# A change to a kernel

A Trainium2 kernel in raw Bass. Each change is traced through the code before it is run; then its result is given, and at the end why.

## The inputs

From the reference program:

~~~python
kernel_name = 'mk_vit_tower_d1_tok_img768_r4_ab8a28'
~~~

The reference program's inputs, by name, type and shape:

~~~text
x: float32 [64, 3, 128, 128]
L0_tok_patch_w: float32 [192, 3, 16, 16]
L0_tok_patch_b: float32 [192]
L0_tok_ln_g: float32 [192]
L0_tok_ln_b: float32 [192]
L0_tok_qkv_w: float32 [192, 576]
L0_tok_qkv_b: float32 [576]
L0_tok_proj_w: float32 [192, 192]
L0_tok_proj_b: float32 [192]
L0_tok_ff1_w: float32 [192, 768]
L0_tok_ff1_b: float32 [768]
L0_tok_ff2_w: float32 [768, 192]
L0_tok_ff2_b: float32 [192]
L0_attn_in_proj_weight: float32 [576, 192]
L0_attn_in_proj_bias: float32 [576]
L0_attn_logit_scale: float32 [12, 1, 1]
L0_attn_head_scale: float32 [12, 1, 1]
L0_attn_out_w: float32 [192, 192]
L0_attn_out_b: float32 [192]
L0_ffn_wq: float32 [192, 192]
L0_ffn_bq: float32 [192]
L0_ffn_wk: float32 [192, 192]
L0_ffn_bk: float32 [192]
L0_ffn_wv: float32 [192, 192]
L0_ffn_bv: float32 [192]
L0_ffn_wo: float32 [192, 192]
L0_ffn_bo: float32 [192]
L0_ffn_ln1_g: float32 [192]
L0_ffn_ln1_b: float32 [192]
L0_ffn_ln2_g: float32 [192]
L0_ffn_ln2_b: float32 [192]
L0_ffn_fc1_w: float32 [768, 192]
L0_ffn_fc1_b: float32 [768]
L0_ffn_fc2_w: float32 [192, 768]
L0_ffn_fc2_b: float32 [192]
L0_ffn_r_ln_g: float32 [192]
L0_ffn_r_ln_b: float32 [192]
L0_ffn_r_in_w: float32 [128, 192]
L0_ffn_r_in_b: float32 [128]
L0_ffn_r_o1_w: float32 [128, 256]
L0_ffn_r_o1_b: float32 [128]
L0_ffn_r_o2_w: float32 [64, 128]
L0_ffn_r_o2_b: float32 [64]
L0_ffn_r_o3_w: float32 [4, 64]
L0_ffn_r_o3_b: float32 [4]
L0_ffn_lra_down: float32 [3, 64, 192]
L0_ffn_lra_up: float32 [3, 192, 64]
~~~

## The kernel

This version passes the check below. Parts that the changes do not touch are left out, as marked.

~~~python
from contextlib import ExitStack
import numpy as np
import concourse.bass as bass
from concourse import mybir
F32 = mybir.dt.float32
ALU = mybir.AluOpType
ACT = mybir.ActivationFunctionType
AX = mybir.AxisListType.X
IMAGES, SEQ, DIM, HEADS, MLP = 64, 64, 192, 12, 768
PATCH, CHANNELS = 16, 3
FEATS = CHANNELS * PATCH * PATCH
P = 128
HALF = DIM // 2
HD = DIM // HEADS
HH = HEADS // 2
TOKENS = IMAGES * SEQ
GROUP = 512
TILES = GROUP // P
GROUPS = TOKENS // GROUP
KP = FEATS // P
KM = MLP // P
PART = 256
PARTS = TOKENS // PART
UNITS = 2 * TOKENS // P
UPP = 2 * PART // P
UPG = 8
# ... lines 27 to 31 left out
NORM_MIN2 = 1e-24
def sweep(engine, turns, lags, body):
    for i in range(lags + 1):
        body(i, lambda lag, i=i: 0 <= i - lag < turns)
    with engine.Fori(lags + 1, turns) as i:
# ... lines 37 to 42 stand in the diff
    engine.wait_ge(sem, value)
def waits(engine, *pairs):
    values = [v for _, v in pairs]
    for v in values:
        if not isinstance(v, int):
            engine.compute_val(v)
    for (sem, _), value in zip(pairs, values):
        wait(engine, sem, value)
class Memory:
# ... lines 52 to 57 left out
    def sb(self, name, shape):
        return self.ctx.enter_context(self.nc.sbuf_tensor(f"{self.phase}_{name}", shape, F32))
    def ps(self, name, shape=(P, 512)):
        return self.ctx.enter_context(self.nc.psum_tensor(f"{self.phase}_{name}", list(shape), F32))
    def sem(self, name):
        self.held.append(self.nc.alloc_semaphore(f"{self.phase}_{name}"))
        return self.held[-1]
    def sems(self, name, n):
        return [self.sem(f"{name}{i}") for i in range(n)]
def load_weights(nc, mem, w, ins):
    done = {k: mem.sem(f"loaded_{k}") for k in ("patch", "ff", "tok", "cos", "ffn")}
    counts = dict.fromkeys(done, 0)
    plan = {k: [] for k in done}
    def take(which, dst, src):
        plan[which].append((dst, src))
        counts[which] += 16
    def chunked(which, name, key, rows, chunks, cols, bias=None):
# ... lines 75 to 107 left out
    chunked("ffn", "ffn_proj", "ffn_proj_w", HALF, 2, DIM, "ffn_bo")
    chunked("ffn", "fc2", "fc2_w", P, KM, DIM)
    spread("ffn", "fc2_b", "ffn_fc2_b", DIM)
    chunked("ffn", "r_o1", "r_o1_w", RHD, 2, RHD)
    column("ffn", "r_o1_b", "ffn_r_o1_b", RHD, 1)
    plain("ffn", "r_o2", "r_o2_w", RHD, RH2)
    column("ffn", "r_o2_b", "ffn_r_o2_b", RH2, 1)
    w["r_o3"] = mem.sb("r_o3", [RH2 + 1, 2 * BITS])
    take("ffn", w["r_o3"][0:RH2, :], ins["r_o3_w"])
    take("ffn", w["r_o3"][RH2:RH2 + 1, :], ins["ffn_r_o3_b"].rearrange("(a n) -> a n", a=1))
    chunked("ffn", "lra_down", "lra_down", HALF, 2, RANK3)
    chunked("ffn", "lra_up", "lra_up", HALF, 2, DIM)
    for name in ("r_ln_g", "r_ln_b", "ln1_g", "ln1_b", "ln2_g", "ln2_b"):
        column("ffn", name, "ffn_" + name, HALF, 2)
    w["fold_bias"] = mem.sb("fold_bias", [1, RHD + 3 * DIM + MLP])
    for at, key, n in ((0, "ffn_r_in_b", RHD), (RHD, "ffn_qkv_b", 3 * DIM), (RHD + 3 * DIM, "ffn_fc1_b", MLP)):
        take("ffn", w["fold_bias"][0:1, at:at + n], ins[key].rearrange("(a n) -> a n", a=1))
    w["done"], w["counts"], w["plan"] = done, counts, plan
def start_loads(engine, w, which):
    for dst, src in w["plan"][which]:
        engine.dma_start(dst, src).then_inc(w["done"][which], 16)
# ... lines 129 to 134 left out
def span(n, size):
    return slice(n * size, (n + 1) * size)
# ... lines 137 to 143 stand in the diff
        vare = mem.sb("vare", [P, TILES])
        power = mem.sb("power", [P, TILES])
# ... lines 146 to 150 left out
        xT = mem.sb("xT", [HALF + 1, 2, GROUP])
        hT = mem.sb("hT", [P, KM, GROUP])
        yT = mem.sb("yT", [HALF, 2, GROUP])
        ps_patch = [mem.ps(f"ps_patch{i}") for i in range(2)]
# ... lines 155 to 161 stand in the diff
        evacuated = mem.sem("evacuated")
        counted = mem.sem("counted")
# ... lines 164 to 174 left out
        y_ready = mem.sem("y_ready")
        x1_stored = mem.sem("x1_stored")
        y_stored = mem.sem("y_stored")
        with nc.Block() as block:
# ... lines 179 to 190 stand in the diff
                        sp.dma_start(x1_dram[i - 1], x1[:, :, :]).then_inc(x1_stored, 16)
# ... lines 192 to 205 stand in the diff
                            wait(pe, xt_ready, 2 * (i - 2) + c + 1 if not (isinstance(i, int) and i < 2) else 0)
                            for t in range(TILES):
# ... lines 208 to 218 stand in the diff
                        wait(pe, xt_ready, 2 * i)
                        for k in range(KM):
                            wait(pe, gelued, KM * (i - 1) + k - 1)
                            layer(pe, ps_h[k % 2][:, :], [w["ff1"][0:HALF, 0, span(k, P)], w["ff1"][0:HALF + 1, 1, span(k, P)]],
                                  halves(xT, slice(0, GROUP))).then_inc(hidden, 1)
                        for m in range(2):
                            wait(pe, y_ready, 2 * (i - 1) + m - 1)
                            for k in range(KM):
                                if m == 0:
                                    wait(pe, gelued, KM * (i - 1) + k + 1)
# ... lines 229 to 239 stand in the diff
                            act.activation(hT[:, k, :], ps_h[k % 2][:, :], ACT.Gelu_apprx_tanh).then_inc(gelued, 1)
                        for m in range(2):
                            wait(act, y_summed, 2 * (i - 1) + m + 1)
# ... lines 243 to 249 stand in the diff
                pool.wait_ge(w["done"]["patch"], w["counts"]["patch"])
# ... lines 251 to 257 stand in the diff
                        for t in range(TILES):
                            wait(pool, normed, TILES * i + t + 1)
                            pool.tensor_tensor(xg[:, t, :], xn[:, t, :], w["ln_g"][:, :], ALU.mult).then_inc(gained, 1)
                        wait(pool, x1_stored, 16 * i)
                        wait(pool, turned, 2 * i)
# ... lines 263 to 274 stand in the diff
                            wait(dve, hidden, KM * (i - 1))
                            dve.tensor_copy(xT[0:HALF, c, :], ps_t[c][0:HALF, :]).then_inc(xt_ready, 1)
                    if active(0):
                        for t in range(TILES):
                            wait(dve, patched, TILES * i + t + 1)
                            dve.tensor_tensor(xr[:, t, :], ps_patch[t % 2][:, 0:DIM], w["patch_b"][:, :], ALU.add).then_inc(evacuated, 1)
                            wait(dve, evacuated, TILES * i + t + 1)
                            dve.bn_stats(stats[:, t, :], xr[:, t, :]).then_inc(counted, 1)
                            dve.drain()
                            dve.bn_aggr(mv[:, t, :], stats[:, t, :]).then_inc(measured, 1)
                        wait(dve, measured, TILES * i + TILES)
                        dve.tensor_scalar(vare[:, :], mv[:, :, 1], EPS, None, ALU.add).then_inc(varied, 1)
                        wait(dve, rooted, i + 1)
                        wait(dve, gained, TILES * i)
# ... lines 289 to 301 stand in the diff
    score_scale = 1.0 if cos else float(HD) ** -0.5
    Q0, K0, V0 = 0, DIM, 2 * DIM
    with ExitStack() as ctx:
        mem = Memory(nc, ctx, kind)
        xT = mem.sb("xT", [HALF + 1, 2, 2, PART])
        qkT = mem.sb("qkT", [P, 2, 4, PART])
        kmask = mem.sb("kmask", [P, 2, 2, HH, PART])
        vblk = mem.sb("vblk", [P, 2, 4, HH, 2 * HD])
# ... lines 310 to 315 left out
        if cos:
            square = mem.sb("square", [P, 2, 2 * DIM])
# ... lines 318 to 324 stand in the diff
            qkn = mem.sb("qkn", [P, 2, 2 * DIM])
        else:
# ... lines 327 to 332 left out
        ps_x = [mem.ps(f"ps_x{i}") for i in range(2)]
        ps_r = mem.ps("ps_r")
        ps_v = ps_r if cos else ps_x[0]
        const_set = mem.sem("const_set")
        x_loaded = mem.sems("x_loaded", 2)
        v_mm, v_ready = mem.sem("v_mm"), mem.sem("v_ready")
        kmask_loaded = mem.sems("kmask_loaded", 2)
# ... lines 340 to 350 left out
        if cos:
            qk_mm = mem.sem("qk_mm")
# ... lines 353 to 364 stand in the diff
            projected = mem.sem("projected")
            out_ready = mem.sem("out_ready")
            res_loaded = mem.sems("res_loaded", 2)
            stored = mem.sems("stored", 2)
        def part(i, u, lag):
            q, r = divmod(u - lag, UPP)
            return 2 * i + q, q % 2, i + q // 2, r
        def run(engine, step, peeled=0):
            turns = UNITS // UPG
            for i in range(2):
                for u in range(UPG):
                    step(i, u, lambda lag, i=i, u=u: 0 <= i * UPG + u - lag < UNITS)
            with engine.Fori(2, turns - peeled) as i:
                for u in range(UPG):
                    step(i, u, lambda lag: True)
            for i in range(turns - peeled, turns + 2):
                for u in range(UPG):
                    step(i, u, lambda lag, i=i, u=u: 0 <= i * UPG + u - lag < UNITS)
        with nc.Block() as block:
            @block.sync
            def _(sp):
# ... lines 386 to 395 left out
                sp.wait_ge(const_set, 5)
# ... lines 397 to 419 left out
            def _(pe):
                pe.wait_ge(*loaded)
                pe.wait_ge(const_set, 5)
# ... lines 423 to 429 left out
                def step(i, u, active):
                    if active(L_S):
                        n, (j, par, before, r) = UPG * i + (u - L_S), part(i, u, L_S)
                        c, t, ring = r % 2, r // 2, (u - L_S) % 2
                        if r == 0:
                            wait(pe, kmask_loaded[par], 16 * HH * (before + 1))
# ... lines 436 to 451 left out
                    j, par, before, r = part(i, u, 0)
                    if active(0) and cos and r == 0:
                        wait(pe, x_loaded[par], 16 * (before + 1))
                        for t in range(2):
                            wait(pe, qk_ready, 2 * (j - 1) + t + 1 if not (isinstance(j, int) and j == 0) else 0)
                            layer(pe, ps_x[t][:, 0:2 * DIM], [xT[0:HALF, par, 0, span(t, P)], xT[0:HALF + 1, par, 1, span(t, P)]],
                                  [qkv_w[0:HALF, 0, 0:2 * DIM], qkv_w[0:HALF + 1, 1, 0:2 * DIM]]).then_inc(qk_mm, 1)
                    if active(0) and cos and r == 2:
                        for t in range(2):
                            wait(pe, qkn_ready, 2 * j + t + 1)
# ... lines 462 to 464 left out
                    if active(0) and not cos and r == 0:
                        wait(pe, x_loaded[par], 16 * (before + 1))
# ... lines 467 to 471 left out
                    j, par, before, r = part(i, u, L_V)
                    if active(L_V) and r == 0:
                        if cos:
                            wait(pe, v_ready, j)
                        else:
                            wait(pe, k_ready, min(j + 2, PARTS) if isinstance(j, int) else j + 2)
                        for a in range(4):
                            for odd in range(2):
                                c0 = V0 + odd * HALF
                                last = layer(pe, ps_v[span(odd, SEQ), span(a, HALF)],
                                             [xT[0:HALF, par, 0, span(a, SEQ)], xT[0:HALF + 1, par, 1, span(a, SEQ)]],
                                             [qkv_w[0:HALF, 0, c0:c0 + HALF], qkv_w[0:HALF + 1, 1, c0:c0 + HALF]])
                        last.then_inc(v_mm, 1)
                    if active(L_PV):
                        n, (j, par, before, r) = UPG * i + (u - L_PV), part(i, u, L_PV)
# ... lines 487 to 492 left out
                        for a in range(2):
                            for b in range(3):
                                last = pe.matmul(ps_o[span(b, 2 * HD), c * P + a * SEQ:c * P + (a + 1) * SEQ],
                                                 vblk[:, par, 2 * t + a, 3 * c + b, :], probsT[:, ring, b, span(a, SEQ)],
                                                 start=True, stop=True)
                        last.then_inc(mixed, 1)
                    if not cos and active(L_PROJ):
                        j, par, before, r = part(i, u, L_PROJ)
# ... lines 501 to 508 left out
            def _(act):
                if cos:
# ... lines 511 to 516 stand in the diff
                        wait(act, mixed, n - 1)
                        act.activation(probsT[:, ring, :, :].rearrange("p b q -> p (b q)"), ps_pt[ring][:, 0:3 * P],
                                       ACT.Copy).then_inc(pt_ready, 1)
                    if active(L_S):
                        n = UPG * i + (u - L_S)
                        wait(act, shift_done, n + 1)
                        wait(act, turned, n - 3)
                        act.activation(probs[:, (u - L_S) % 4, :, :], shifted[:, (u - L_S) % 2, :, :], ACT.Exp,
                                       scale=score_scale).then_inc(exped, 1)
                    j, par, before, r = part(i, u, 0)
                    if active(0) and not cos and r == 1:
                        wait(act, q_mm, j + 1)
# ... lines 529 to 539 stand in the diff
                            if t == 0:
                                wait(act, scored, UPP * (j - 1))
                                wait(act, kmask_loaded[par], 16 * HH * before)
                            act.activation(qkT[0:HALF, par, :, span(t, P)],
                                           ps_x[t][0:HALF, :].rearrange("p (c t) -> p c t", c=4), ACT.Copy).then_inc(qk_ready, 1)
                run(act, step)
            @block.gpsimd
# ... lines 547 to 566 stand in the diff
                        pool.tensor_tensor(probs[:, ring, :, :], probs[:, ring, :, :],
                                           rtotal[:, ring % 2, :].unsqueeze(2).to_broadcast([P, HH, SEQ]),
                                           ALU.mult).then_inc(weighted, 1)
                run(pool, step)
            @block.vector
            def _(dve):
                dve.memset(xT[HALF:HALF + 1, :, :, :], 1.0).then_inc(const_set, 1)
                dve.memset(qkT[HALF:P, :, :, :], 0.0).then_inc(const_set, 1)
                if not cos:
                    dve.memset(oT[HALF:HALF + 1, :, :, :], 1.0)
                dve.memset(vblk[:, :, :, :, :], 0.0).then_inc(const_set, 1)
                if cos:
# ... lines 579 to 584 stand in the diff
                    if active(L_PV + 1) and r % 2:
                        t = r // 2
                        wait(dve, mixed, UPP * j + 2 * t + 2)
# ... lines 588 to 593 left out
                    if not cos:
                        j, par, before, r = part(i, u, L_PROJ + 1)
                        if active(L_PROJ + 1) and r % 2:
                            t = r // 2
                            wait(dve, projected, 2 * j + t + 1)
                            wait(dve, res_loaded[par], 16 * (before + 1))
                            wait(dve, stored[par], 16 * before)
                            if kind == "tok":
                                dve.tensor_tensor(outb[:, par, t, :], ps_r[:, 0:DIM], res[:, par, t, :], ALU.add).then_inc(out_ready, 1)
                            else:
                                dve.scalar_tensor_tensor(outb[:, par, t, :], ps_r[:, 0:DIM], res[:, par, t, DIM:DIM + 1],
                                                         res[:, par, t, 0:DIM], ALU.mult, ALU.add).then_inc(out_ready, 1)
# ... lines 606 to 612 stand in the diff
                                              qk_scale[:, t, :].unsqueeze(2).to_broadcast([P, 2 * HEADS, HD]),
                                              ALU.mult).then_inc(qkn_ready, 1)
                    if active(L_S):
                        n, ring = UPG * i + (u - L_S), (u - L_S) % 2
                        scores = ps_s[ring][:, 0:HH * SEQ].rearrange("p (h k) -> p h k", k=SEQ)
                        wait(dve, scored, n + 1)
                        dve.tensor_reduce(rowmax[:, ring, :], scores, AX, ALU.max).then_inc(maxed, 1)
                        wait(dve, maxed, n + 1)
                        wait(dve, exped, n - 1)
                        dve.tensor_tensor(shifted[:, ring, :, :], scores,
                                          rowmax[:, ring, :].unsqueeze(2).to_broadcast([P, HH, SEQ]), ALU.subtract).then_inc(shift_done, 1)
                    if active(L_SUM):
                        n, ring = UPG * i + (u - L_SUM), (u - L_SUM) % 2
                        wait(dve, exped, n + 1)
                        dve.tensor_reduce(total[:, ring, :], probs[:, (u - L_SUM) % 4, :, :], AX, ALU.add).then_inc(summed, 1)
                        wait(dve, summed, n + 1)
# ... lines 629 to 642 stand in the diff
                        dve.tensor_copy(qkT[0:HALF, par, 2:4, :],
                                        ps_x[0][0:HALF, :].rearrange("p (c t) -> p c t", c=2)).then_inc(k_ready, 1)
                    j, par, before, r = part(i, u, L_V)
                    if active(L_V) and r == 0:
                        wait(dve, v_mm, j + 1)
                        wait(dve, mixed, UPP * (j - 1))
                        for odd in range(2):
                            last = dve.tensor_copy(vblk[span(odd, SEQ), par, :, :, span(odd, HD)],
                                                   ps_v[span(odd, SEQ), 0:4 * HALF].rearrange("p (a b d) -> p a b d", a=4, d=HD))
                        last.then_inc(v_ready, 1)
                run(dve, step)
def mlp_phase(nc, w, x2_dram, h_dram, big):
    with ExitStack() as ctx:
        mem = Memory(nc, ctx, "mlp")
        x2 = mem.sb("x2", [P, TILES, DIM])
        x2b = mem.sb("x2b", [P, TILES, DIM])
        xT = mem.sb("xT", [HALF + 1, 2, GROUP])
        hT = mem.sb("hT", [P, KM, GROUP])
# ... lines 661 to 664 left out
        power = mem.sb("power", [P, TILES])
# ... lines 666 to 671 left out
        const_set = mem.sem("const_set")
# ... lines 673 to 686 left out
        with nc.Block() as block:
            @block.sync
            def _(sp):
                def turn(i, active):
                    if active(0):
                        waits(sp, (biased, i), (turned, 2 * i))
                        sp.dma_start(x2[:, :, :], x2_dram[i]).then_inc(x2_loaded, 16)
                    if active(1):
                        wait(sp, added, TILES * i)
                        sp.dma_start(h_dram[i - 1], h[:, :, :]).then_inc(h_stored, 16)
                sweep(sp, GROUPS, 2, turn)
                sp.wait_ge(h_stored, 16 * GROUPS)
            @block.tensor
            def _(pe):
                pe.wait_ge(const_set, 2)
                def turn(i, active):
                    if active(1):
                        wait(pe, xt_ready, 2 * i)
                        for k in range(KM):
                            wait(pe, gelued, KM * (i - 1) + k - 1)
                            layer(pe, ps_h[k % 2][:, :], [w["ff1"][0:HALF, 0, span(k, P)], w["ff1"][0:HALF + 1, 1, span(k, P)]],
                                  halves(xT, slice(0, GROUP))).then_inc(hidden, 1)
                    if active(2):
                        wait(pe, normed, i - 1)
                        for c in range(2):
                            wait(pe, u_ready, 2 * (i - 3) + c + 1 if not (isinstance(i, int) and i < 3) else 0)
# ... lines 713 to 715 left out
                    if active(0):
                        wait(pe, x2_loaded, 16 * (i + 1))
                        for c in range(2):
                            wait(pe, xt_ready, 2 * (i - 1) + c + 1 if not (isinstance(i, int) and i < 1) else 0)
# ... lines 720 to 730 left out
            def _(act):
                def turn(i, active):
                    if active(1):
                        for k in range(KM):
                            wait(act, hidden, KM * (i - 1) + k + 1)
                            wait(act, summed, TILES * (i - 1))
                            act.activation(hT[:, k, :], ps_h[k % 2][:, :], ACT.Gelu_apprx_tanh).then_inc(gelued, 1)
                    if active(2):
                        for c in range(2):
                            wait(act, u_turned, 2 * (i - 2) + c + 1)
                            columns = big[0:HALF, c, :].rearrange("p (n b) -> p b n", b=IMAGES)
                            act.activation(columns[:, bass.ds(8 * (i - 2), 8), :],
                                           ps_u[c][0:HALF, :].rearrange("p (b n) -> p b n", n=SEQ), ACT.Copy).then_inc(u_ready, 1)
                sweep(act, GROUPS, 2, turn)
            @block.gpsimd
            def _(pool):
                pool.memset(power[:, :], -0.5).then_inc(const_set, 1)
                pool.wait_ge(const_set, 2)
                def turn(i, active):
                    if active(1):
                        wait(pool, x2_loaded, 16 * i)
                        wait(pool, added, TILES * (i - 1))
                        pool.tensor_tensor(x2b[:, :, :], x2[:, :, :],
                                           w["ff2_b"][:, :].unsqueeze(1).to_broadcast([P, TILES, DIM]), ALU.add).then_inc(biased, 1)
                        wait(pool, varied, i)
                        pool.tensor_tensor(rstd[:, :], vare[:, :], power[:, :], ALU.pow).then_inc(rooted, 1)
                sweep(pool, GROUPS, 2, turn)
            @block.vector
            def _(dve):
                dve.memset(xT[HALF:HALF + 1, :, :], 1.0).then_inc(const_set, 1)
                def turn(i, active):
# ... lines 762 to 766 left out
                    if active(1):
                        wait(dve, biased, i)
                        wait(dve, h_stored, 16 * (i - 1))
                        for t in range(TILES):
                            n = TILES * (i - 1) + t + 1
                            wait(dve, summed, n)
                            dve.tensor_tensor(h[:, t, :], ps_f[t % 2][:, 0:DIM], x2b[:, t, :], ALU.add).then_inc(added, 1)
# ... lines 774 to 778 left out
                        dve.tensor_scalar(vare[:, :], mv[:, :, 1], EPS, None, ALU.add).then_inc(varied, 1)
# ... lines 780 to 786 left out
def fold_phase(nc, w):
    jobs = (("r_in", "r_ln", RHD, 0), ("ffn_qkv", "ln1", 3 * DIM, RHD), ("fc1", "ln2", MLP, RHD + 3 * DIM))
    pieces = [(name, norm, a, min(a + 512, n), at) for name, norm, n, at in jobs for a in range(0, n, 512)]
    with ExitStack() as ctx:
        mem = Memory(nc, ctx, "fold")
# ... lines 792 to 795 left out
        scaled = mem.sem("scaled")
        placed = mem.sem("placed")
        with nc.Block() as block:
            @block.tensor
            def _(pe):
                pe.wait_ge(w["done"]["ffn"], w["counts"]["ffn"])
                for (name, norm, a, b, at), bank in zip(pieces, banks):
                    raw = w[name + "_raw"]
                    layer(pe, bank[0:1, 0:b - a], [w[norm + "_b"][:, c:c + 1] for c in range(2)],
                          [raw[:, c, a:b] for c in range(2)]).then_inc(shifted, 1)
            @block.vector
            def _(dve):
                dve.wait_ge(w["done"]["ffn"], w["counts"]["ffn"])
                dve.wait_ge(w["done"]["cos"], w["counts"]["cos"])
                for name, norm, n, at in jobs:
                    for c in range(2):
                        dve.tensor_scalar(w[name][0:HALF, c, :], w[name + "_raw"][:, c, :], w[norm + "_g"][:, c:c + 1], None,
                                          ALU.mult).then_inc(scaled, 1)
                for c in range(2):
                    dve.tensor_scalar(w["cos_proj"][0:HALF, c, :], w["cos_proj"][0:HALF, c, :], w["head_scale"][:, c:c + 1], None,
                                      ALU.mult).then_inc(scaled, 1)
                for n, (name, norm, a, b, at) in enumerate(pieces):
                    dve.wait_ge(shifted, n + 1)
                    dve.tensor_tensor(bias_row[0:1, at + a:at + b], banks[n][0:1, 0:b - a], w["fold_bias"][0:1, at + a:at + b],
                                      ALU.add).then_inc(rowed, 1)
                dve.wait_ge(scaled, 2 * len(jobs) + 2)
# ... lines 822 to 827 left out
def router_phase(nc, w, big, h_dram, h4_dram, z_dram, bits_dram, zn_dram):
    with ExitStack() as ctx:
        mem = Memory(nc, ctx, "router")
# ... lines 831 to 836 left out
        power = mem.sb("power", [P, TILES])
# ... lines 838 to 857 left out
        const_set = mem.sem("const_set")
# ... lines 859 to 879 left out
        with nc.Block() as block:
            @block.sync
            def _(sp):
                def turn(i, active):
                    if active(0):
                        wait(sp, added, TILES * i)
                        sp.dma_start(h[:, :, :], h_dram[i]).then_inc(h_loaded, 16)
                    if active(1):
                        wait(sp, added, TILES * i)
                        sp.dma_start(h4_dram[i - 1], h4[:, :, :]).then_inc(h4_stored, 16)
                        wait(sp, z_ready, TILES * i)
                        sp.dma_start(z_dram[i - 1], z[:, :, :]).then_inc(z_stored, 16)
                    if active(2):
                        wait(sp, znt_ready, 2 * (i - 1))
                        for a in range(2):
                            sp.dma_start(zn_dram[2 * (i - 2) + a], znT[0:HALF, :, span(a, PART)]).then_inc(zn_stored, 16)
                    if active(3):
                        wait(sp, route_step, RS * (i - 2))
                        sp.dma_start(bits_dram[i - 3], route[:, :, :]).then_inc(bits_stored, 16)
                sweep(sp, GROUPS, 3, turn)
                sp.wait_ge(h4_stored, 16 * GROUPS)
                sp.wait_ge(z_stored, 16 * GROUPS)
                sp.wait_ge(zn_stored, 32 * GROUPS)
                sp.wait_ge(bits_stored, 16 * GROUPS)
            @block.tensor
            def _(pe):
                pe.wait_ge(const_set, 5)
                def turn(i, active):
                    if active(3):
                        wait(pe, mean_ready, i - 2)
                        wait(pe, h1_ready, i - 3)
                        layer(pe, ps_1[:, :].rearrange("p (b n) -> p b n", n=SEQ), [w["r_o1"][:, 0, :], w["r_o1"][:, 1, :]],
                              [eT[:, :].rearrange("p (b n) -> p b n", n=SEQ),
                               emean[:, :].unsqueeze(2).to_broadcast([P, 8, SEQ])]).then_inc(h1_mm, 1)
# ... lines 914 to 923 left out
                    if active(2):
                        wait(pe, zn_ready, i - 1)
                        for c in range(2):
                            wait(pe, znt_ready, 2 * (i - 3) + c + 1 if not (isinstance(i, int) and i < 3) else 0)
# ... lines 928 to 936 left out
                    if active(2):
                        wait(pe, znt_ready, 2 * (i - 1))
                        wait(pe, e_ready, i - 2)
                        layer(pe, ps_e[:, :], [w["r_in"][0:HALF, 0, :], w["r_in"][0:HALF + 1, 1, :]],
                              halves(znT, slice(0, GROUP))).then_inc(e_mm, 1)
                sweep(pe, GROUPS, 3, turn)
            @block.scalar
            def _(act):
                def turn(i, active):
                    if active(3):
                        wait(act, h1_mm, i - 2)
                        wait(act, h2_mm, i - 3)
                        act.activation(h1[:, :], ps_1[:, :], ACT.Gelu, bias=w["r_o1_b"][:, 0:1]).then_inc(h1_ready, 1)
                    if active(0):
                        wait(act, projected, TILES * i)
                        for c in range(2):
                            columns = big[0:HALF, c, :].rearrange("p (n b) -> p b n", b=IMAGES)
                            act.activation(oT[0:HALF, c, :].rearrange("p (b n) -> p b n", n=SEQ), columns[:, bass.ds(8 * i, 8), :],
                                           ACT.Copy).then_inc(o_ready, 1)
                    if active(3):
                        wait(act, h2_mm, i - 2)
                        wait(act, l_mm, i - 3)
                        act.activation(h2[0:RH2, :], ps_2[0:RH2, :], ACT.Gelu, bias=w["r_o2_b"][:, 0:1]).then_inc(h2_ready, 1)
                    if active(2):
                        for c in range(2):
                            wait(act, turned, 2 * (i - 2) + c + 1)
                            wait(act, e_mm, i - 2)
                            wait(act, zn_stored, 32 * (i - 2))
                            act.activation(znT[0:HALF, c, :], ps_t[c][0:HALF, :], ACT.Copy).then_inc(znt_ready, 1)
                        wait(act, e_mm, i - 1)
                        wait(act, h1_mm, i - 2)
                        act.activation(eT[:, :], ps_e[:, :], ACT.Gelu).then_inc(e_ready, 1)
                sweep(act, GROUPS, 3, turn)
            @block.gpsimd
            def _(pool):
                pool.memset(power[:, :], -0.5).then_inc(const_set, 1)
                pool.wait_ge(const_set, 5)
                def turn(i, active):
                    if active(1):
                        wait(pool, varied, i)
                        pool.tensor_tensor(rstd[:, :], vare[:, :], power[:, :], ALU.pow).then_inc(rooted, 1)
                        wait(pool, var_step, 3 * i)
                        pool.tensor_tensor(rz[:, :], varz3[:, :], power[:, :], ALU.pow).then_inc(z_rooted, 1)
                sweep(pool, GROUPS, 3, turn)
            @block.vector
            def _(dve):
# ... lines 983 to 987 left out
                def turn(i, active):
# ... lines 989 to 1045 left out
def last_phase(nc, w, h5_dram, bits_dram, h4_dram, out_dram):
    with ExitStack() as ctx:
        mem = Memory(nc, ctx, "last")
# ... lines 1049 to 1056 left out
        power = mem.sb("power", [P, TILES])
# ... lines 1058 to 1072 left out
        const_set = mem.sem("const_set")
# ... lines 1074 to 1090 left out
        with nc.Block() as block:
            @block.sync
            def _(sp):
                def turn(i, active):
                    if active(0):
                        wait(sp, normed, i)
                        sp.dma_start(h5[:, :, :], h5_dram[i]).then_inc(h5_loaded, 16)
                    if active(1):
                        wait(sp, out_ready, TILES * (i - 1))
                        sp.dma_start(h5r[:, :, :], h5_dram[i - 1]).then_inc(r_loaded, 16)
                        sp.dma_start(bits[:, :, :], bits_dram[i - 1]).then_inc(r_loaded, 16)
                    if active(2):
                        waits(sp, (based, i - 2), (down_ready, TILES * (i - 2)))
                        sp.dma_start(h4[:, :, :], h4_dram[i - 2]).then_inc(s_loaded, 16)
                        sp.dma_start(select[:, :, :], bits_dram[i - 2]).then_inc(s_loaded, 16)
                    if active(3):
                        wait(sp, fin_ready, TILES * (i - 2))
                        sp.dma_start(out_dram[i - 3], fin[:, :, :]).then_inc(stored, 16)
# ... lines 1109 to 1111 left out
            def _(pe):
# ... lines 1113 to 1122 left out
                def turn(i, active):
# ... lines 1124 to 1170 left out
            def _(act):
                def turn(i, active):
                    if active(2):
                        for k in range(KM):
                            wait(act, hidden, KM * (i - 2) + k + 1)
                            wait(act, summed, TILES * (i - 2))
                            act.activation(hT[:, k, :], ps_h[k % 2][:, :], ACT.Gelu).then_inc(gelued, 1)
                    if active(3):
                        for c in range(2):
                            wait(act, o_turned, 2 * (i - 3) + c + 1)
                            wait(act, downed, TILES * (i - 3))
                            act.activation(outT[:, c, :], ps_t[c][0:HALF, :], ACT.Copy).then_inc(ot_ready, 1)
                        for c in range(2):
                            wait(act, d_turned, 2 * (i - 3) + c + 1)
                            wait(act, upped, TILES * (i - 3))
                            act.activation(downT[:, c, :], ps_t[c][0:HALF, :], ACT.Copy).then_inc(dt_ready, 1)
                sweep(act, GROUPS, 3, turn)
            @block.gpsimd
            def _(pool):
                pool.memset(power[:, :], -0.5).then_inc(const_set, 1)
                pool.wait_ge(const_set, 2)
                def turn(i, active):
                    if active(1):
                        wait(pool, varied, i)
                        pool.tensor_tensor(rstd[:, :], vare[:, :], power[:, :], ALU.pow).then_inc(rooted, 1)
                    if active(3):
                        wait(pool, s_loaded, 32 * (i - 2))
                        wait(pool, out_ready, TILES * (i - 2))
                        wait(pool, fin_ready, TILES * (i - 3))
                        pool.tensor_tensor(base[:, :, :], h4[:, :, :], out[:, :, :], ALU.add).then_inc(based, 1)
                sweep(pool, GROUPS, 3, turn)
            @block.vector
            def _(dve):
                dve.memset(xT[HALF:HALF + 1, :, :], 1.0).then_inc(const_set, 1)
                def turn(i, active):
# ... lines 1206 to 1260 left out
        mem = Memory(nc, ctx, "weights")
# ... lines 1262 to 1265 left out
        patch_phase(nc, w, ins["patches"], tiles4(s["x1"]), s["y"])
        attention_phase(nc, w, "tok", lambda j: s["y"][j], tiles2(s["x1"]), tiles2(s["x2"]), None)
# ... lines 1268 to 1273 left out
        attention_phase(nc, w, "ffn", lambda j: s["zn"][j], tiles2(s["zb"]), tiles2(s["h5"]), None)
# ... lines 1275 to 1334 left out
~~~

## The check

Each version is built for the chip and then run in the instruction-level simulator with its race detector on. The run must end, and the outputs must be finite and agree with the reference within bounds. A version can fail by a data race, a semaphore race, a deadlock, NaN or inf, wrong values, a read of memory that it has not written, or a refusal by the build. The simulator fills memory that was never written with NaN and refuses most reads of bytes that still belong to an earlier tile.

## Change 1, to the kernel above

~~~diff
--- before.py
+++ after.py
@@ -37,6 +37,14 @@
         body(i, lambda lag: True)
     for i in range(turns, turns + lags):
         body(i, lambda lag, i=i: 0 <= i - lag < turns)
+def sweep_pairs(engine, turns, lags, body):
+    for i in range(2):
+        body(i, i, lambda lag, i=i: 0 <= i - lag < turns)
+    with engine.Fori(1, turns // 2) as pair:
+        for a in range(2):
+            body(2 * pair + a, a, lambda lag: True)
+    for i in range(turns, turns + lags):
+        body(i, i % 2, lambda lag, i=i: 0 <= i - lag < turns)
 def wait(engine, sem, value):
     if isinstance(value, int) and value <= 0:
         return
@@ -137,7 +145,7 @@
 def patch_phase(nc, w, patches, x1_dram, y_dram):
     with ExitStack() as ctx:
         mem = Memory(nc, ctx, "patch")
-        raw = mem.sb("raw", [P, KP, GROUP])
+        raw = mem.sb("raw", [P, 2, KP, GROUP])
         xr = mem.sb("xr", [P, TILES, DIM])
         stats = mem.sb("stats", [P, TILES, 6])
         mv = mem.sb("mv", [P, TILES, 2])
@@ -155,7 +163,7 @@
         ps_t = [mem.ps(f"ps_t{i}") for i in range(2)]
         ps_h = [mem.ps(f"ps_h{i}") for i in range(2)]
         ps_y = [mem.ps(f"ps_y{i}") for i in range(2)]
-        raw_loaded = mem.sem("raw_loaded")
+        raw_loaded = mem.sems("raw_loaded", 2)
         const_set = mem.sem("const_set")
         posb_set = mem.sem("posb_set")
         patched = mem.sem("patched")
@@ -179,12 +187,14 @@
             @block.sync
             def _(sp):
                 start_loads(sp, w, "patch")
-                def turn(i, active):
-                    if active(0):
-                        wait(sp, patched, TILES * i)
-                        sp.dma_start(raw[:, :, :], patches[i]).then_inc(raw_loaded, 16)
-                    if isinstance(i, int) and i == 0:
-                        for which in ("ff", "tok", "cos", "ffn"):
+                sp.dma_start(raw[:, 0, :, :], patches[0]).then_inc(raw_loaded[0], 16)
+                start_loads(sp, w, "ff")
+                def turn(i, par, active):
+                    if active(0) and not (isinstance(i, int) and i == 0):
+                        wait(sp, patched, TILES * (i - 1))
+                        sp.dma_start(raw[:, par, :, :], patches[i]).then_inc(raw_loaded[par], 16)
+                    if isinstance(i, int) and i == 1:
+                        for which in ("tok", "cos", "ffn"):
                             start_loads(sp, w, which)
                     if active(1):
                         wait(sp, placed, TILES * i)
@@ -192,14 +202,14 @@
                         wait(sp, y_ready, 2 * i)
                         for a in range(2):
                             sp.dma_start(y_dram[2 * (i - 1) + a], yT[:, :, span(a, PART)]).then_inc(y_stored, 16)
-                sweep(sp, GROUPS, 1, turn)
+                sweep_pairs(sp, GROUPS, 1, turn)
                 sp.wait_ge(x1_stored, 16 * GROUPS)
                 sp.wait_ge(y_stored, 32 * GROUPS)
             @block.tensor
             def _(pe):
                 pe.wait_ge(w["done"]["patch"], w["counts"]["patch"])
                 pe.wait_ge(const_set, 2)
-                def turn(i, active):
+                def turn(i, par, active):
                     if active(1):
                         wait(pe, placed, TILES * i)
                         for c in range(2):
@@ -208,11 +218,11 @@
                                 last = pe.transpose(ps_t[c][0:HALF, span(t, P)], x1[:, t, span(c, HALF)], w["ident"][:, :])
                             last.then_inc(turned, 1)
                     if active(0):
-                        wait(pe, raw_loaded, 16 * i + 16)
+                        wait(pe, raw_loaded[par], 16 * (i // 2 + 1) if isinstance(i, int) else 8 * (i - par) + 16)
                         for t in range(TILES):
                             wait(pe, evacuated, TILES * i + t - 1)
                             layer(pe, ps_patch[t % 2][:, 0:DIM],
-                                  [raw[:, k, span(t, P)] for k in range(KP)],
+                                  [raw[:, par, k, span(t, P)] for k in range(KP)],
                                   [w["patch_w"][:, k, :] for k in range(KP)]).then_inc(patched, 1)
                     if active(1):
                         wait(pe, w["done"]["ff"], w["counts"]["ff"])
@@ -229,11 +239,11 @@
                                 last = pe.matmul(ps_y[m][0:HALF, :], w["ff2"][:, k, span(m, HALF)], hT[:, k, :],
                                                  start=(k == 0), stop=(k == KM - 1))
                             last.then_inc(y_summed, 1)
-                sweep(pe, GROUPS, 1, turn)
+                sweep_pairs(pe, GROUPS, 1, turn)
             @block.scalar
             def _(act):
                 act.wait_ge(w["done"]["ff"], w["counts"]["ff"])
-                def turn(i, active):
+                def turn(i, par, active):
                     if active(1):
                         for k in range(KM):
                             wait(act, hidden, KM * (i - 1) + k + 1)
@@ -243,7 +253,7 @@
                             wait(act, y_stored, 32 * (i - 1))
                             act.activation(yT[:, m, :], ps_y[m][0:HALF, :], ACT.Identity,
                                            bias=w["ff2_col"][:, m:m + 1]).then_inc(y_ready, 1)
-                sweep(act, GROUPS, 1, turn)
+                sweep_pairs(act, GROUPS, 1, turn)
             @block.gpsimd
             def _(pool):
                 pool.memset(power[:, :], -0.5).then_inc(const_set, 1)
@@ -251,7 +261,7 @@
                 pool.tensor_tensor(posb[:, :], w["ln_b"][:, :], w["pe"][:, :], ALU.add).then_inc(posb_set, 1)
                 pool.wait_ge(const_set, 2)
                 pool.wait_ge(posb_set, 1)
-                def turn(i, active):
+                def turn(i, par, active):
                     if active(0):
                         wait(pool, varied, i + 1)
                         pool.tensor_tensor(rstd[:, :], vare[:, :], power[:, :], ALU.pow).then_inc(rooted, 1)
@@ -263,12 +273,12 @@
                         for t in range(TILES):
                             wait(pool, gained, TILES * i + t + 1)
                             pool.tensor_tensor(x1[:, t, :], xg[:, t, :], posb[:, :], ALU.add).then_inc(placed, 1)
-                sweep(pool, GROUPS, 1, turn)
+                sweep_pairs(pool, GROUPS, 1, turn)
             @block.vector
             def _(dve):
                 dve.memset(xT[HALF:HALF + 1, :, :], 1.0).then_inc(const_set, 1)
                 dve.wait_ge(w["done"]["patch"], w["counts"]["patch"])
-                def turn(i, active):
+                def turn(i, par, active):
                     if active(1):
                         for c in range(2):
                             wait(dve, turned, 2 * (i - 1) + c + 1)
@@ -289,13 +299,13 @@
                         for t in range(TILES):
                             dve.tensor_scalar(xn[:, t, :], xr[:, t, :], mv[:, t, 0:1], rstd[:, t:t + 1],
                                               ALU.subtract, ALU.mult).then_inc(normed, 1)
-                sweep(dve, GROUPS, 1, turn)
+                sweep_pairs(dve, GROUPS, 1, turn)
 def attention_phase(nc, w, kind, x_src, res_dram, out_dram, big):
     cos = kind == "cos"
     qkv_w = w[{"tok": "tok_qkv", "cos": "cos_qkv", "ffn": "ffn_qkv"}[kind]]
     proj_w = w[{"tok": "tok_proj", "cos": "cos_proj", "ffn": "ffn_proj"}[kind]]
     loaded = w["done"][kind], w["counts"][kind]
-    L_S = 6 if cos else 4
+    L_S = 7 if cos else 4
     L_SUM, L_T, L_PV, L_V = L_S + 1, L_S + 3, L_S + 4, 5
     L_PROJ = L_PV + 1
     row = ROW if kind == "ffn" else DIM
@@ -318,7 +328,10 @@
             norm2 = mem.sb("norm2", [P, 2, 2 * HEADS])
             floor2 = mem.sb("floor2", [P, 2, 2 * HEADS])
             rnorm = mem.sb("rnorm", [P, 2, 2 * HEADS])
-            power = mem.sb("power", [P, 2, 2 * HEADS])
+            log2 = mem.sb("log2", [P, 2, 2 * HEADS])
+            half_sq = mem.sb("half_sq", [P, 2, 2 * HEADS])
+            product = mem.sb("product", [P, 2, 2 * HEADS])
+            scaled = mem.sb("scaled", [P, 2, 2 * HEADS])
             qk_scale = mem.sb("qk_scale", [P, 2, 2 * HEADS])
             scale_min = mem.sb("scale_min", [P, HEADS])
             gain = mem.sb("gain", [P, 2 * HEADS])
@@ -353,12 +366,14 @@
             squared = mem.sem("squared")
             norm_summed = mem.sem("norm_summed")
             floored = mem.sem("floored")
-            norm_inv = mem.sem("norm_inv")
-            norm_ready = mem.sem("norm_ready")
+            logged = mem.sem("logged")
+            guessed = mem.sem("guessed")
+            newton = mem.sem("newton")
             qkn_ready = mem.sem("qkn_ready")
             qkt = mem.sem("qkt")
             qk_ready = mem.sem("qk_ready")
-            power_set, capped, gain_set = mem.sem("power_set"), mem.sem("capped"), mem.sem("gain_set")
+            capped, gain_set = mem.sem("capped"), mem.sem("gain_set")
+            NS = 4
         else:
             k_mm, q_mm = mem.sem("k_mm"), mem.sem("q_mm")
             k_ready, q_ready = mem.sem("k_ready"), mem.sem("q_ready")
@@ -511,6 +526,12 @@
                     act.wait_ge(capped, 1)
                     act.activation(gain[:, 0:HEADS], scale_min[:, :], ACT.Exp).then_inc(gain_set, 1)
                 def step(i, u, active):
+                    j, par, before, r = part(i, u, 0)
+                    if active(0) and cos and r == 1:
+                        for t in range(2):
+                            wait(act, qk_mm, 2 * j + t + 1)
+                            wait(act, norm_summed, 2 * (j - 1) + t + 1 if not (isinstance(j, int) and j == 0) else 0)
+                            act.activation(square[:, t, :], ps_x[t][:, 0:2 * DIM], ACT.Square).then_inc(squared, 1)
                     if active(L_T):
                         n, ring = UPG * i + (u - L_T), (u - L_T) % 2
                         wait(act, turned, n + 1)
@@ -529,11 +550,13 @@
                         wait(act, scored, UPP * (j - 1))
                         act.activation(qkT[0:HALF, par, 0:2, :], ps_x[1][0:HALF, :].rearrange("p (c t) -> p c t", c=2),
                                        ACT.Copy).then_inc(q_ready, 1)
-                    if active(0) and cos and r == 0:
-                        for t in range(2):
-                            wait(act, qk_mm, 2 * j + t + 1)
-                            wait(act, norm_summed, 2 * (j - 1) + t + 1 if not (isinstance(j, int) and j == 0) else 0)
-                            act.activation(square[:, t, :], ps_x[t][:, 0:2 * DIM], ACT.Square).then_inc(squared, 1)
+                    if active(0) and cos and r == 1:
+                        wait(act, floored, j + 1)
+                        wait(act, guessed, j)
+                        act.activation(log2[:, :, :], floor2[:, :, :], ACT.Ln).then_inc(logged, 1)
+                        wait(act, logged, j + 1)
+                        wait(act, newton, NS * j)
+                        act.activation(rnorm[:, :, :], log2[:, :, :], ACT.Exp, scale=-0.5).then_inc(guessed, 1)
                     if active(0) and cos and r == 2:
                         for t in range(2):
                             wait(act, qkt, 2 * j + t + 1)
@@ -547,20 +570,7 @@
             def _(pool):
                 pool.memset(kmask[:, 0, :, :, :], 0.0).then_inc(const_set, 1)
                 pool.memset(kmask[:, 1, :, :, :], 0.0).then_inc(const_set, 1)
-                if cos:
-                    pool.memset(power[:, :, :], -0.5).then_inc(power_set, 1)
-                    pool.wait_ge(power_set, 1)
-                    pool.wait_ge(gain_set, 2)
-                    pool.wait_ge(const_set, 5)
                 def step(i, u, active):
-                    j, par, before, r = part(i, u, 0)
-                    if cos and active(0) and r == 0:
-                        wait(pool, floored, j + 1)
-                        pool.tensor_tensor(rnorm[:, :, :], floor2[:, :, :], power[:, :, :], ALU.pow).then_inc(norm_inv, 1)
-                        wait(pool, norm_inv, j + 1)
-                        wait(pool, qkn_ready, 2 * j)
-                        for t in range(2):
-                            pool.tensor_tensor(qk_scale[:, t, :], rnorm[:, t, :], gain[:, :], ALU.mult).then_inc(norm_ready, 1)
                     if active(L_SUM):
                         n, ring = UPG * i + (u - L_SUM), (u - L_SUM) % 4
                         wait(pool, inverted, n + 1)
@@ -579,6 +589,7 @@
                     dve.wait_ge(*loaded)
                     dve.tensor_scalar(scale_min[:, :], w["logit_scale"][:, :], LOGIT_SCALE_MAX, None, ALU.min).then_inc(capped, 1)
                     dve.memset(gain[:, HEADS:2 * HEADS], 1.0).then_inc(gain_set, 1)
+                    dve.wait_ge(gain_set, 2)
                 dve.wait_ge(const_set, 5)
                 def step(i, u, active):
                     j, par, before, r = part(i, u, L_PV + 1)
@@ -606,7 +617,23 @@
                     j, par, before, r = part(i, u, 0)
                     if cos and active(0) and r == 1:
                         for t in range(2):
-                            wait(dve, norm_ready, 2 * j + t + 1)
+                            wait(dve, squared, 2 * j + t + 1)
+                            dve.tensor_reduce(norm2[:, t, :], square[:, t, :].rearrange("p (h d) -> p h d", d=HD), AX,
+                                              ALU.add).then_inc(norm_summed, 1)
+                        wait(dve, norm_summed, 2 * j + 2)
+                        dve.tensor_scalar(floor2[:, :, :], norm2[:, :, :], NORM_MIN2, None, ALU.max).then_inc(floored, 1)
+                    if cos and active(0) and r == 2:
+                        wait(dve, guessed, j + 1)
+                        n = NS * j
+                        dve.scalar_tensor_tensor(half_sq[:, :, :], rnorm[:, :, :], -0.5, rnorm[:, :, :], ALU.mult, ALU.mult).then_inc(newton, 1)
+                        dve.tensor_tensor(scaled[:, :, :], rnorm[:, :, :], gain[:, :].unsqueeze(1).to_broadcast([P, 2, 2 * HEADS]),
+                                          ALU.mult).then_inc(newton, 1)
+                        wait(dve, newton, n + 2)
+                        dve.tensor_tensor(product[:, :, :], half_sq[:, :, :], floor2[:, :, :], ALU.mult).then_inc(newton, 1)
+                        wait(dve, newton, n + 3)
+                        dve.scalar_tensor_tensor(qk_scale[:, :, :], product[:, :, :], 1.5, scaled[:, :, :], ALU.add, ALU.mult).then_inc(newton, 1)
+                        wait(dve, newton, n + 4)
+                        for t in range(2):
                             wait(dve, qkt, 2 * (j - 1) + t + 1 if not (isinstance(j, int) and j == 0) else 0)
                             dve.tensor_tensor(qkn[:, t, :].rearrange("p (h d) -> p h d", d=HD),
                                               ps_x[t][:, 0:2 * DIM].rearrange("p (h d) -> p h d", d=HD),
@@ -629,14 +656,6 @@
                         wait(dve, weighted, n - 1)
                         dve.reciprocal(rtotal[:, ring, :], total[:, ring, :]).then_inc(inverted, 1)
                     j, par, before, r = part(i, u, 0)
-                    if cos and active(0) and r == 0:
-                        for t in range(2):
-                            wait(dve, squared, 2 * j + t + 1)
-                            dve.tensor_reduce(norm2[:, t, :], square[:, t, :].rearrange("p (h d) -> p h d", d=HD), AX,
-                                              ALU.add).then_inc(norm_summed, 1)
-                        wait(dve, norm_summed, 2 * j + 2)
-                        wait(dve, norm_inv, j)
-                        dve.tensor_scalar(floor2[:, :, :], norm2[:, :, :], NORM_MIN2, None, ALU.max).then_inc(floored, 1)
                     if not cos and active(0) and r == 0:
                         wait(dve, k_mm, j + 1)
                         wait(dve, kmask_loaded[par], 16 * HH * before)
~~~

### Trace

1. The hunks in order.
 - `sweep_pairs` is a new driver that runs two turns per hardware trip and passes a parity.
 - `raw` becomes `[P, 2, KP, GROUP]` and `raw_loaded` becomes two semaphores.
 - Patch sync: group 0's load and the `ff` loads are hoisted, later loads go to `raw[:, par]`, and tok/cos/ffn loads move to i == 1.
 - Patch PE: a new wait value on `raw_loaded[par]`, and `raw[:, par, k, ...]` as operand. The patch act, pool and vector turns only change signature.
 - Attention: `L_S` goes from 6 to 7 for cos.
 - Cos buffers: `power` goes; `log2`, `half_sq`, `product`, `scaled` come.
 - Cos semaphores: `norm_inv`, `norm_ready`, `power_set` go; `logged`, `guessed`, `newton` and `NS = 4` come.
 - Act: the Square block moves to the top of the step at r == 1, and Ln and Exp are added at r == 1.
 - Pool: the pow/mult block and its start waits go.
 - DVE: a wait on `gain_set`; reductions and floor at r == 1; Newton and the qkn writes at r == 2; the old r == 0 block goes.

2. `sweep_pairs` with GROUPS = 4096/512 = 8. The prologue gives i = 0, 1; `Fori(1, 4)` gives i = 2..7; the epilogue gives i = 8 with only lag 1 active. Every group occurs once. At i = 0, `active(1)` is False. This agrees with the old prologue of lags+1 = 2 turns.

3. Does a load overwrite `raw[:, par]` while PE reads it? For i = 2 sync waits `patched` >= 4*(2-1) = 4, so group 0's matmuls are done. For i = 7 it waits 24, so group 5 is done. For i = 1 the value is 0 and slot 1 is fresh. PE waits: i = 0 gives 16, i = 1 gives 16 on the other semaphore, i = 2 gives 8*2+16 = 32, i = 3 gives 8*(3-1)+16 = 32, i = 7 gives 64. Each semaphore gets 16 per load with at most one load outstanding, because the next is issued only after PE passed the previous one. The suspicion of a mixed count, which the Trainium skill's page on DMA raises for two DMAs sharing a semaphore, closes here. `raw` grows by 6*512*4 = 12 KiB per partition; the total cannot be formed from the printed lines.

4. The hoisted loads: `ff` starts before turn 0 and the others at i == 1. Act waits `done["ff"]`, which needs nothing from act, so that closes.

5. Cos chain on values, part j. Act's Square waits `qk_mm` 2j+t+1 and `norm_summed` of the previous part, which guards `square`. DVE reduces after `squared`, waits `norm_summed` 2j+2, and floors. Is `floor2` overwritten while act's Ln of the previous part reads it? DVE's r == 2 of part j-1 waited `guessed` j, and Exp follows Ln through `logged`, so Ln is done. `rnorm` is rewritten only after `newton` 4j, when the previous Newton ended. `log2` is protected by `wait(act, guessed, j)`.

6. Newton arithmetic: half_sq = -0.5*y*y; product = half_sq*floor2; qk_scale = (product + 1.5)*(y*gain). This is the rsqrt iteration. The dependent steps carry waits n+2, n+3, n+4, which the Trainium skill's VectorE page requires, since a same-engine read after write is not safe by itself. `gain` is covered by `gain_set` 2. All operands are SBUF tiles written before use, and Ln's input is at least 1e-24. No fault of value is seen.

7. Now the lag. With `L_S = 7`: `L_SUM` = 8, `L_T` = 10, `L_PV` = 11, while `L_V` stays 5. UPP = 4, UPG = 8, UNITS = 64. The largest lag shown is `L_PV + 1` = 12, below the 16 units of prologue and tail, so every unit runs.

8. Are the waits between the fixed-lag work and the shifted work still satisfiable? First `qkT`: act at step 4j+2 waits `scored` 4(j-1), met by unit 4j-5, which PE scores at step 4j-5+7 = 4j+2. The score block stands at the top of PE's step, before the transposes, so this one still resolves within the step.

9. Next `vblk`. DVE runs `if active(L_V) and r == 0:` at step 4j+5 with `wait(dve, mixed, UPP * (j - 1))`. For j = 2 that is step 13 (i = 1, u = 5) and `mixed` >= 4. PE increments `mixed` once per unit through `last.then_inc(mixed, 1)`, so the fourth increment belongs to n = 3, done at step 3 + 11 = 14 (i = 1, u = 6). Under the old lag it was step 3 + 10 = 13.

10. Can PE reach the end of step 14 while DVE stands in step 13? At step 14, `part(1, 6, 0)` has divmod(6, 4) = (1, 2), so j = 3 and r = 2, with `active(0)` true. PE then runs, ahead of its L_PV block, `if active(0) and cos and r == 2:` with `wait(pe, qkn_ready, 2 * j + t + 1)`, which is 7 for t = 0. The `if active(L_PV):` block comes later in the same step.

11. Who supplies `qkn_ready` = 7? Only DVE, in `if cos and active(0) and r == 2:`. For part 3 that is DVE's step 14. Parts 0, 1 and 2 (steps 2, 6, 10) give six increments. DVE issues in program order and cannot enter step 14 until its step 13 `wait(dve, mixed, 4)` passes.

12. Could `mixed` reach 4 otherwise? Units 0, 1, 2 run at steps 11, 12, 13 and give 3. No other printed line increments `mixed`. Lines 436 to 451 and 487 to 492 are left out, but both key waits and their order are printed. So PE waits for `qkn_ready` 7 and DVE waits for `mixed` 4: a closed cycle that no timing opens.

13. The same test on the old version: n = 3 ran at PE step 13, where r = 1 for lag 0, so no `qkn_ready` wait stood ahead of it. The new lag places it behind the r == 2 wait.

14. Remaining places: the removed pool waits on `const_set` and `gain_set` went with the block that used `gain`, and the moved reader on DVE waits for both. Act's Square read of `ps_x` and DVE's qkn read of it are ordered through `guessed`.

15. Weighing: the patch changes and the Newton dataflow hold as far as printed. The cycle between PE step 14 and DVE step 13 of the cos phase is certain on every schedule and comes before any output of the cos phase is finished. The forecast is a deadlock.

Verdict before the run: it deadlocks (chance of passing: 3 in 100).

### Result

The version deadlocked.

~~~text
DeadlockException: Deadlock detected!
simulate(): machine quiescent with 48 timeline(s) still parked — deadlock:
  core 0 I-3446: parked on SemWait { wait: SyncWait { sync_type: semaphore, id: 132, ant_name: Some("cos_qk_ready"), wait_mode: sem_ge_imm, wait_value: Some(8), wait_reg: None }, receive_overhead_ns: 0 }
  core 0 I-3713: parked on SemWait { wait: SyncWait { sync_type: semaphore, id: 130, ant_name: Some("cos_qkn_ready"), wait_mode: sem_ge_imm, wait_value: Some(7), wait_reg: None }, receive_overhead_ns: 29 }
  core 0 I-4288: parked on SemWait { wait: SyncWait { sync_type: semaphore, id: 114, ant_name: Some("cos_shift_done"), wait_mode: sem_ge_imm, wait_value: Some(8), wait_reg: None }, receive_overhead_ns: 4 }
  core 0 I-4521: parked on SemWait { wait: SyncWait { sync_type: semaphore, id: 117, a
~~~

## Trying a fix

Step 12 found this fault: `cos_qkn_ready` parked at 7 is PE's step-14 wait; the `mixed` wait lies beyond the cut message. `L_V` must follow the new `L_S`: at 6, DVE supplies `qkn_ready` 7 before waiting for `mixed` 4, and the new score lag stays.

~~~diff
--- before.py
+++ after.py
@@ -307,5 +307,5 @@
     loaded = w["done"][kind], w["counts"][kind]
     L_S = 7 if cos else 4
-    L_SUM, L_T, L_PV, L_V = L_S + 1, L_S + 3, L_S + 4, 5
+    L_SUM, L_T, L_PV, L_V = L_S + 1, L_S + 3, L_S + 4, 6 if cos else 5
     L_PROJ = L_PV + 1
     row = ROW if kind == "ffn" else DIM
~~~

DVE's wait for `mixed` 4 moves to step 14, below the r == 2 block that releases PE's transposes; PE then runs its V products and the fourth unit. Part and slot indices follow `L_V`, and other kinds keep 5. The new risk is a left-out sync wait on `v_mm`, now met one step later; PE's printed order leaves slack before the next x load is needed. A second fault hidden behind the deadlock remains possible, but less likely than a pass. Chance of passing: 86 in 100.

The patched version passed the check.

The run confirms that the cycle is gone and the outputs agree; the patched version was not run on a chip. The patch cures the fault and keeps `L_S = 7`, giving up one step of lead for the cos value products. The forecast's sync wait on `v_mm` was a guess at left-out lines.

## Why change 1 failed

The rule comes from the code: a wait needs an increment that the supplying engine can reach, in its program order, without anything that the waiting engine does only after that wait. Before the change, `L_PV` was 10 and unit 3 was mixed at PE step 13, where `r` is 1 and no `qkn_ready` wait stands ahead. The Trainium skill's page on debugging hangs names unsatisfiable semaphore waits as a cause, so a chip would hang too (not run).

The trace in hindsight. The forecast was right. Steps 9 to 12 decided it, and their numbers hold when recounted. The failing run compared no outputs, so it did not check the values of the patch phase or the Newton steps; the patched version keeps both and passed. Step 15's remark that no cos output is finished rests on left-out DVE lines, because the `L_PV + 1` block runs earlier in step 13. No second fault showed.

To carry over. When one lag of a software pipeline is changed and another stays fixed, recompute for each shared semaphore the step that supplies each increment, and check whether a wait that stands ahead of it on the supplying engine, in that step or an earlier one, needs something that the waiting engine does only later.
